# A change to a kernel

A Trainium2 kernel in raw Bass. Each change is traced through the code before it is run; then its result is given, and at the end why.

## The inputs

From the reference program:

~~~python
kernel_name = 'mk_gnn_resnorm_d4_gnn_r32_1c2ccd'
~~~

The reference program's inputs, by name, type and shape:

~~~text
x: float32 [50000, 64]
src: int32 [50000]
dst: int32 [50000]
edge_type_8: int32 [50000]
edge_weight1: float32 [50000, 1]
L1_gnn_W: float32 [8, 64, 64]
L2_gnn_eW1: float32 [129, 128]
L2_gnn_eb1: float32 [128]
L2_gnn_eW2: float32 [128, 128]
L2_gnn_eb2: float32 [128]
L2_gnn_nW1: float32 [192, 128]
L2_gnn_nb1: float32 [128]
L2_gnn_nW2: float32 [128, 64]
L2_gnn_nb2: float32 [64]
L3_gnn_W1: float32 [64, 64]
L3_gnn_b1: float32 [64]
L3_gnn_W2: float32 [64, 64]
L3_gnn_b2: float32 [64]
L3_gnn_W_emb: float32 [64, 64]
L3_gnn_b_emb: float32 [64]
~~~

## The kernel

This version passes the check below. Parts that the changes do not touch are left out, as marked.

~~~python
import itertools
import numpy as np
import concourse.bass as bass
from concourse import mybir
from contextlib import ExitStack
F32 = mybir.dt.float32
F16 = mybir.dt.float16
BF16 = mybir.dt.bfloat16
I32 = mybir.dt.int32
U16 = mybir.dt.uint16
ALU = mybir.AluOpType
ACT = mybir.ActivationFunctionType
AX = mybir.AxisListType
P = 128
N = 50000
D = 64
HID = 128
REL = 8
QUAD = 4
QUADS = 98
# ... lines 21 to 24 left out
T = QUADS * QUAD
NR = P * T
PADKEY = NR - 1
CH = 28
CHUNKS = T // CH
CROUNDS = CHUNKS // 2
# ... lines 31 to 38 left out
GROUPS = 49
STEPS = GS * GROUPS
BL = 8
BH = 49
# ... lines 43 to 45 left out
UNIT = 28
PARTS = 7
PARTT = T // PARTS
PART = T // QUAD
UQ = UNIT // QUAD
HELD = 128
BATCHES = T // SLOTS
HS = GS // 2
HOTS = 3
AHEAD = 64
XR = 8
XCHUNKS = 7
# ... lines 58 to 63 stand in the diff
    return nc.tensor.matmul(out, a, ident, is_transpose=True, start=True, stop=True)
def clear(nc, sems):
    with nc.Block() as block:
        @block.gpsimd
        def _(pool):
            for s in sems:
                pool.sem_clear(s)
def rounds(eng, count, body, alone=1):
    for i in range(alone):
        body(i, i == 0, False)
# ... lines 74 to 78 left out
def prepare(nc, K, src, dst, rel, ew, x, xp):
    with ExitStack() as ctx:
        def sb(name, shape, dt=F32):
            return ctx.enter_context(nc.sbuf_tensor(f"pre_{name}", shape, dt))
        sems = []
        def sem(name):
            sems.append(ctx.enter_context(nc.semaphore(f"pre_{name}")))
            return sems[-1]
# ... lines 87 to 126 left out
        def _(sp):
            sp.wait_ge(s_padded, 4)
            for n, (_, a, _) in enumerate(lists):
# ... lines 130 to 139 left out
        def _(dve):
            for weights in K["diagonal"]:
                nc.vector.memset(weights, 0.0).then_inc(s_blank, 1)
            for n, (_, _, pad) in enumerate(lists):
# ... lines 144 to 164 left out
            for n, name in enumerate(("src", "dst", "rel", "ew")):
# ... lines 166 to 199 left out
        def _(act):
            act.wait_ge(s_blank, 4)
            for to, of in K["loads"]:
                act.dma_start(to, of).then_inc(s_weights, 16)
# ... lines 204 to 207 left out
class Sorter:
    def __init__(self, nc, K, label, order, name, payload, listing):
        self.nc, self.K, self.label, self.order = nc, K, label, order
# ... lines 211 to 213 left out
    def sem(self, name):
        if name not in self.s:
            self.s[name] = self.K["semaphore"](f"order_{name}")
        return self.s[name]
    def forget(self):
        self.s = {}
    def digits(self, sb):
# ... lines 221 to 225 left out
        self.low16 = sb("low16", [P, T], F16)
    def histogram(self, sb, part_h, part_l, work, p_h, p_j, p_s):
# ... lines 228 to 237 left out
        self.ends = sb("ends", [BH, BL])
        self.starts = sb("starts", [BH, BL])
        self.endi = sb("endi", [BH, BL], I32)
        self.tilei = sb("tilei", [BH, BL], I32)
        self.lastb = sb("lastb", [BH, BL])
        self.groupi = sb("groupi", [BH, 3], I32)
        self.group = sb("group", [BH, 3])
        self.begun = sb("begun", [BH, BL, BATCHES])
        self.done = sb("done", [1, BATCHES])
        self.donei = sb("donei", [1, BATCHES], I32)
# ... lines 248 to 261 stand in the diff
        self.posi = sb("posi", [P, UNIT], I32)
        self.tile = sb("tile", [P, UNIT], I32)
        self.lane = sb("lane", [P, UNIT], I32)
    def step(self, dve, op):
        self.n += 1
        op.then_inc(self.sem("pre"), 1)
        dve.wait_ge(self.sem("pre"), self.n)
    def dve_digits(self, dve):
        nc = self.nc
        self.n = 0
        self.step(dve, nc.vector.tensor_copy(self.lowi[:, :], self.low))
        nc.vector.tensor_copy(self.low16[:, :], self.low).then_inc(self.sem("pre"), 1)
# ... lines 274 to 280 left out
    def hots(self, t0, count, hot_h, hot_l):
        nc, digit = self.nc, self.K["iotab"]
        part = slice(t0, t0 + count)
        nc.vector.tensor_tensor(hot_h, bc(self.bhb[:, part].unsqueeze(2), [P, count, BH]),
                                bc(digit[:, :].unsqueeze(1), [P, count, BH]), ALU.is_equal)
        return nc.vector.tensor_tensor(hot_l, bc(self.blb[:, part].unsqueeze(2), [P, count, BL]),
                                       bc(digit[:, 0:BL].unsqueeze(1), [P, count, BL]), ALU.is_equal)
    def dve_hots(self, dve, c):
# ... lines 289 to 291 left out
        self.hots(c * PARTT, PARTT, self.part_h[r], self.part_l[r]).then_inc(self.sem("onehot"), 1)
    def pe_counts(self, pe, c):
        pe.wait_ge(self.sem("onehot"), c + 1)
# ... lines 295 to 311 left out
        nc, K = self.nc, self.K
# ... lines 313 to 318 left out
        self.nc.tensor.matmul(self.p_s[0:BH, 0:1], self.K["after"][0:BH, 0:BH], self.row[:, :],
                              start=True, stop=True).then_inc(self.sem("base"), 1)
    def dve_starts(self, dve):
        nc, K = self.nc, self.K
# ... lines 323 to 341 left out
        nc, K = self.nc, self.K
# ... lines 343 to 360 left out
        nc, K = self.nc, self.K
# ... lines 362 to 375 left out
    def dve_table(self, dve):
        nc, K, order = self.nc, self.K, self.order
# ... lines 378 to 432 left out
        nc.vector.tensor_tensor(order["table"][:, :], self.within[:, :], order["table"][:, :], ALU.bitwise_or
                                ).then_inc(self.sem("steps"), 1)
    def dve_payload(self, dve):
        nc, K, place = self.nc, self.K, self.place
        other, third, extra = self.payload
        nc.vector.tensor_copy(place[:, :, 0], flat(K[other])).then_inc(self.sem("place"), 1)
        nc.vector.scalar_tensor_tensor(out=place[:, :, 1], in0=self.low, scalar=float(P), in1=self.high,
                                       op0=ALU.mult, op1=ALU.add).then_inc(self.sem("place"), 1)
        if third == "rel":
            nc.vector.scalar_tensor_tensor(out=place[:, :, 2], in0=flat(K["src"]), scalar=float(REL),
                                           in1=flat(K["rel"]), op0=ALU.mult, op1=ALU.add
                                           ).then_inc(self.sem("place"), 1)
        else:
            nc.vector.tensor_copy(place[:, :, 2], flat(K[third])).then_inc(self.sem("place"), 1)
        if extra is None:
# ... lines 448 to 459 stand in the diff
                                                     scalar=self.low[:, t:t + 1], in1=self.K["before"][:, :],
# ... lines 461 to 472 stand in the diff
                                bc(self.unit_low(u).unsqueeze(2), [P, UNIT, 2, BL]), ALU.mult).then_inc(s_pos, 1)
        dve.wait_ge(s_pos, m + 1)
        nc.vector.tensor_reduce(self.first[:, :, :], self.found[:, :, :, :], AX.X, ALU.add).then_inc(s_pos, 1)
        dve.wait_ge(s_pos, m + 2)
        nc.vector.scalar_tensor_tensor(out=self.pos[:, :], in0=self.first[:, :, 0], scalar=256.0,
                                       in1=self.rank[:, part], op0=ALU.mult, op1=ALU.add).then_inc(s_pos, 1)
        dve.wait_ge(s_pos, m + 3)
        nc.vector.tensor_tensor(self.posi[:, :], self.pos[:, :], self.first[:, :, 1], ALU.add).then_inc(s_pos, 1)
        dve.wait_ge(s_pos, m + 4)
        nc.vector.tensor_scalar(self.tile[:, :], self.posi[:, :], 7, None, ALU.logical_shift_right).then_inc(s_pos, 1)
        nc.vector.tensor_scalar(self.lane[:, :], self.posi[:, :], P - 1, None, ALU.bitwise_and).then_inc(s_pos, 1)
        dve.wait_ge(s_pos, m + 6)
        nc.vector.scalar_tensor_tensor(out=self.target[:, part], in0=self.lane[:, :], scalar=float(T),
                                       in1=self.tile[:, :], op0=ALU.mult, op1=ALU.add).then_inc(s_pos, 1)
        dve.wait_ge(s_pos, m + 7)
# ... lines 488 to 501 stand in the diff
            mm = self.nc.tensor.matmul(self.p_ht[q % len(self.p_ht)][0:BH, j, :], self.tile_high(q * QUAD + j), self.K["identb"][:, :],
                                       start=True, stop=True)
        mm.then_inc(self.sem("pht"), 1)
    def pe_lookup(self, pe, q):
        h = q % 2
        u = q // UQ
        pe.wait_ge(self.sem("hott"), q + 1)
        if u >= len(self.p_v) and q % UQ == 0:
            pe.wait_ge(self.sem("pos"), 8 * (u - len(self.p_v)) + 1)
        for j in range(QUAD):
            t = q * QUAD + j
            at = (t % UNIT) * 2 * BL
            mm = self.nc.tensor.matmul(self.p_v[u % len(self.p_v)][:, at:at + 2 * BL], self.hott[h][:, j, :],
                                       self.order["prior16"][:, t, :, :].rearrange("p c l -> p (c l)"),
                                       start=True, stop=True)
        mm.then_inc(self.sem("found"), 1)
    def act_hott(self, act, q):
        h = q % 2
        act.wait_ge(self.sem("pht"), q + 1)
        if q >= 2:
            act.wait_ge(self.sem("found"), q - 1)
        self.nc.scalar.copy(self.hott[h][:, :, :], self.p_ht[q % len(self.p_ht)][0:BH, :, :]).then_inc(self.sem("hott"), 1)
    def pool_put(self, pool, t, s_put, before):
        if t == 0:
            pool.wait_ge(self.sem("place"), 4)
        if t % UNIT == 0:
            pool.wait_ge(self.sem("target"), t // UNIT + 1)
# ... lines 529 to 533 left out
def order_sources(nc, K, sort, x, y):
    with ExitStack() as ctx:
        def sb(name, shape, dt=F32):
            return ctx.enter_context(nc.sbuf_tensor(f"s_{name}", shape, dt))
        def ps(name, shape):
            return ctx.enter_context(nc.psum_tensor(f"s_{name}", shape, F32))
        def sem(name):
            return sort.sem(name)
        HC = CH // 2
        hot_h = sb("hot_h", [P, T, BH], BF16)
        hot_l = sb("hot_l", [P, T, BL], BF16)
        work = sb("work", [P, BL * T])
        hot_high = [sb(f"hot_high{h}", [P, QUAD, P], F16) for h in range(2)]
        hot_low = [sb(f"hot_low{h}", [P, QUAD, T], F16) for h in range(2)]
        NX = 4
        LAG = 2
        xc = [sb(f"xc{h}", [P, HC, D]) for h in range(NX)]
        p_k = [ps(f"p_k{h}", [P, QUAD, P]) for h in range(2)]
        p_ht = [ps(f"p_ht{h}", [P, QUAD, P]) for h in range(2)]
        p_v = [ps(f"p_v{h}", [P, 512]) for h in range(2)]
        p_deg = [ps(f"p_deg{n}", [P, 512]) for n in range(2)]
        parts = [slice(c * PARTT, (c + 1) * PARTT) for c in range(PARTS)]
# ... lines 556 to 562 stand in the diff
        row16 = sb("row16", [9, HID], BF16)
        rows = sb("rows", [9, HID])
        which = sb("which", [9, 3])
        s_bias = sem("bias")
        s_weights = K["semaphore"]("weights")
        s_xp = K["semaphore"]("x_padded")
        sort.p_steps = p_v[0]
        s_hot = sem("hot")
        s_deg = sem("deg")
        s_root = sem("root")
# ... lines 573 to 578 left out
        before = K["landed"]()
# ... lines 580 to 608 left out
        def _(dve):
# ... lines 610 to 628 left out
            for q in range(QUADS):
                sort.dve_rank(dve, q)
                degree_hots(q)
                if (q + 1) % UQ == 0:
                    sort.dve_unit(dve, q // UQ)
# ... lines 634 to 636 left out
            present = sort.rank
            scaled = 0
            for q in range(QUADS):
# ... lines 640 to 648 left out
                if q >= 8 and q % 3 == 2 and scaled < HCHUNKS:
# ... lines 650 to 655 left out
                    nc.vector.tensor_tensor(xc[h][:, :, :], xc[h][:, :, :],
                                            bc(K["dis"][:, c * HC:(c + 1) * HC].unsqueeze(2), [P, HC, D]), ALU.mult
# ... lines 658 to 673 left out
            for parts, to in biases:
# ... lines 675 to 687 left out
                step(nc.vector.tensor_copy(to[:, :, :], bc(kept[:, :].unsqueeze(1), [3, QUAD, D])))
# ... lines 689 to 702 left out
        def _(pe):
# ... lines 704 to 714 left out
            sort.pe_spread(pe, 0)
            for q in range(QUADS):
                if q + 1 < QUADS:
                    sort.pe_spread(pe, q + 1)
                sort.pe_lookup(pe, q)
# ... lines 720 to 724 left out
        def _(act):
            for c in range(PARTS):
                sort.act_counts(act, c)
            for q in range(QUADS):
                sort.act_hott(act, q)
# ... lines 730 to 736 left out
def stair_pass(nc, label, K, order, column, source, sums, fresh=None, sort=None, extra=None, turned=None,
               start=None, scale=None):
    with ExitStack() as ctx:
        def sb(name, shape, dt=F32):
            return ctx.enter_context(nc.sbuf_tensor(f"{label}_{name}", shape, dt))
# ... lines 742 to 744 left out
        def sem(name):
            sems.append(ctx.enter_context(nc.semaphore(f"stair_{name}")))
            return sems[-1]
# ... lines 748 to 753 left out
        spare = [ps(f"spare{n}", [P, 512]) for n in range(3)]
        s_land = K["slots_dma"]
        before = K["landed"]()
# ... lines 757 to 781 left out
        if start is not None:
# ... lines 783 to 785 left out
            begin = start.rearrange("(p t) f -> p (t f)", p=P)
        if turned is not None:
            keyt = sb("keyt", [KS, 7, P], F16)
            s_pkeyt = sem("pkeyt")
            s_keyt = sem("keyt")
            s_turned = sem("turned")
        if extra is not None:
            extrat = sb("extrat", [PART, QUAD, P])
            extra16 = sb("extra16", [PART, QUAD, 3, P], BF16)
            s_parts = sem("parts")
            s_pextra = sem("pextra")
            s_extrat = sem("extrat")
            s_extra = sem("extra")
        if sort is not None:
            sort.digits(sb)
# ... lines 801 to 806 stand in the diff
        @block.gpsimd
        def _(pool):
            if fresh is not None:
                pool.wait_ge(s_index, 1)
            for i in range(T):
                if i >= HELD and i % SLOTS == 0:
                    pool.wait_ge(s_room, (i - HELD) // SLOTS + 1)
                if i >= SLOTS:
                    pool.wait_ge(s_land[i % SLOTS], before + 16 * (i // SLOTS))
                pool.indirect_dma_start(
# ... lines 817 to 820 left out
        def _(sp):
# ... lines 822 to 824 left out
            for b in range(BATCHES):
                if HELD // SLOTS <= b + 1 < BATCHES:
                    used = sp.value_load(order["used"][0:1, b + 1 - HELD // SLOTS:b + 2 - HELD // SLOTS],
                                         min_val=1, max_val=GROUPS)
# ... lines 829 to 833 left out
                if turned is not None and b == 12:
                    sp.wait_ge(s_keyt, 2)
# ... lines 836 to 839 left out
        def _(dve):
            nc.vector.memset(blank[:, :], 0.0).then_inc(s_blank, 1)
            nc.vector.tensor_copy(nodes[:, 0:P], K["iota"][:, 0:P]).then_inc(s_nodes, 1)
            if fresh is not None:
# ... lines 844 to 854 left out
                for half in range(2):
                    dve.wait_ge(s_pkeys, half + 1)
                    part = slice(half * T, (half + 1) * T)
                    nc.vector.scalar_tensor_tensor(out=order["keys"][:, part], in0=order["keys"][:, part],
                                                   scalar=float(-P), in1=spare[1 + half][:, 0:T],
# ... lines 860 to 862 left out
            for g in range(GROUPS):
                if g >= 2:
                    dve.wait_ge(s_group, g - 1)
                nc.vector.tensor_tensor(hot[g % 2][:, :, :], bc(nodes[:, 0:P].unsqueeze(1), [P, GS, P]),
                                        bc(order["keys"][:, g * GS:(g + 1) * GS].unsqueeze(2), [P, GS, P]),
# ... lines 868 to 883 left out
                if turned is not None and g == 2:
                    for half, (a, b) in enumerate(((0, 4), (4, 7))):
                        dve.wait_ge(s_pkeyt, half + 1)
                        nc.vector.tensor_copy(keyt[:, a:b, :], spare[1 + half][0:KS, 0:(b - a) * P].rearrange(
                            "p (k e) -> p k e", e=P)).then_inc(s_keyt, 1)
                if sort is not None:
# ... lines 890 to 893 left out
                    if 6 <= g < 6 + 3 * PARTS and g % 3 == 0:
                        sort.dve_counts(dve, g // 3 - 2)
                    if g == 26:
                        sort.dve_prefix(dve)
                    if g == 28:
                        sort.dve_starts(dve)
                    if g == 30:
                        sort.dve_split(dve)
                    if g == 32:
                        dve.wait_ge(sort.sem("prior"), 1)
# ... lines 904 to 909 stand in the diff
            for r in range(RING):
                mm = nc.tensor.matmul(ring[:, r * 512:(r + 1) * 512], blank[:, 0:P], blank[:, :], start=True, stop=True)
            if start is not None:
                mm.then_inc(s_begun, 1)
            if fresh is not None:
                pe.wait_ge(s_code, 1)
                for c in range(QUAD):
                    mm = flip128(nc, spare[0][0:PART, c * P:(c + 1) * P], code[:, c * PART:(c + 1) * PART],
                                 K["ident"][:, :])
                mm.then_inc(s_pcode, 1)
                pe.wait_ge(s_codet, 1)
                pe.wait_ge(s_chosen, QUAD)
                for half in range(2):
                    for c in range(QUAD):
                        mm = nc.tensor.matmul(spare[1 + half][:, 0:T], codet[:, c, :],
                                              chosen[:, c, half * T:(half + 1) * T], start=c == 0, stop=c == QUAD - 1)
                    mm.then_inc(s_pkeys, 1)
            if extra is not None:
                pe.wait_ge(s_list, 16)
                for c in range(QUAD):
                    mm = flip128(nc, spare[0][0:PART, c * P:(c + 1) * P],
                                 entry.bitcast(F32)[:, c * PART:(c + 1) * PART, 3], K["ident"][:, :])
                mm.then_inc(s_pextra, 1)
            for g in range(GROUPS):
                _, at = nc.values_load_multi_w_load_instructions(
# ... lines 935 to 938 left out
                for k in range(GS):
                    tile = nc.s_assert_within(
                        at[k] & 0xffff, 0, (HELD - 1) * D,
                        skip_runtime_bounds_check_because="the tile is masked to the ring before it is stored")
                    bucket = nc.s_assert_within(
                        at[k] >> 16, 0, (RING * BL - 1) * D,
# ... lines 945 to 948 left out
                mm.then_inc(s_group, 1)
                if turned is not None and g == 1:
                    for half, (a, b) in enumerate(((0, 4), (4, 7))):
                        for k in range(a, b):
                            mm = flip128(nc, spare[1 + half][0:KS, (k - a) * P:(k - a + 1) * P],
                                         order["keys"][:, k * KS:(k + 1) * KS], K["ident"][:, :])
                        mm.then_inc(s_pkeyt, 1)
                if sort is not None:
                    if 4 <= g < 4 + 3 * PARTS and g % 3 == 1:
                        sort.pe_counts(pe, g // 3 - 1)
# ... lines 959 to 965 stand in the diff
                act.wait_ge(s_pcode, 1)
                nc.scalar.copy(codet[:, :, :], spare[0][0:PART, :].rearrange("p (c e) -> p c e", c=QUAD)
                               ).then_inc(s_codet, 1)
            def load_first(b):
                act.dma_start(first[b % RING][:, :], begin[:, b * 512:(b + 1) * 512]).then_inc(s_first[b % RING], 16)
            def begin_bank(b):
                act.wait_ge(s_first[b % RING], 16 * (b // RING + 1))
                nc.scalar.copy(ring[:, b % RING * 512:(b % RING + 1) * 512], first[b % RING][:, :]).then_inc(s_free, 1)
            def bank_out(m):
                r = m % RING
# ... lines 976 to 978 left out
                for k in range(BL):
                    at = r * 512 + k * D
                    nc.scalar.activation(stage[r][:, k * D:(k + 1) * D], ring[:, at:at + D], ACT.Identity,
# ... lines 982 to 994 left out
            if extra is not None:
                act.wait_ge(s_pextra, 1)
                nc.scalar.copy(extrat[:, :, :], spare[0][0:PART, :].rearrange("p (c e) -> p c e", c=QUAD)
# ... lines 998 to 1002 left out
            for m in range(BANKS):
                r = m % RING
                done = act.value_load(order["banks"][0:1, m:m + 1], min_val=1, max_val=GROUPS)
# ... lines 1006 to 1027 left out
def mlp_pass(nc, K, order, source, expanded, keyrows, ews, messages, sums, weights):
    with ExitStack() as ctx:
        def sb(name, shape, dt=F32):
            return ctx.enter_context(nc.sbuf_tensor(f"m_{name}", shape, dt))
# ... lines 1032 to 1034 left out
        def sem(name):
            sems.append(ctx.enter_context(nc.semaphore(f"mlp_{name}")))
            return sems[-1]
# ... lines 1038 to 1060 left out
        before = K["landed"]()
# ... lines 1062 to 1070 left out
        s_held = sem("held")
# ... lines 1072 to 1095 left out
        spread = expanded.rearrange("(p t) f -> p t f", p=P)
        FARS = AHEAD // SLOTS
        kept = messages.rearrange("(p t) f -> p (t f)", p=P)
        to = sums.rearrange("(p t) f -> p (t f)", p=P)
# ... lines 1100 to 1116 left out
        def _(sp):
# ... lines 1118 to 1129 left out
            def spill(c):
                for r in range(SLOTS):
                    sp.wait_ge(s_land[r], before + 16 * (c + 1))
                sp.dma_start(spread[:, c * SLOTS:(c + 1) * SLOTS, D:2 * D],
# ... lines 1134 to 1145 left out
            for g in range(XCHUNKS + 3, GROUPS):
# ... lines 1147 to 1152 left out
            def load_pair(c):
# ... lines 1154 to 1157 left out
                sp.dma_start(pairs[:, r * 1024:(r + 1) * 1024].rearrange("p (t f) -> p t f", f=2 * D),
                             spread[:, c * SLOTS:(c + 1) * SLOTS, :]).then_inc(s_pair[r], 16)
# ... lines 1160 to 1187 left out
            for b in range(BATCHES):
                r = b % WSLOTS
                if b >= WSLOTS:
                    used = sp.value_load(order["used"][0:1, b - WSLOTS:b - WSLOTS + 1], min_val=1, max_val=GROUPS)
# ... lines 1192 to 1195 left out
        def _(dve):
# ... lines 1197 to 1205 left out
            for g in range(GROUPS):
                if g + 1 < GROUPS:
# ... lines 1208 to 1214 left out
            for q in range(QUADS):
# ... lines 1216 to 1218 left out
                nc.vector.tensor_tensor(biased[q % 2].rearrange("p (t f) -> p t f", f=HID), p_2[:, :, :],
                                        bc(weights["b2"][:, :].unsqueeze(1), [P, QUAD, HID]), ALU.add
# ... lines 1221 to 1225 left out
            def one_hots(g):
                if g >= HOTS:
                    dve.wait_ge(s_half, 2 * (g - HOTS) + 2)
                nc.vector.tensor_tensor(hot[g % HOTS][:, :, :], bc(nodes[:, 0:P].unsqueeze(1), [P, GS, P]),
                                        bc(order["keys"][:, g * GS:(g + 1) * GS].unsqueeze(2), [P, GS, P]),
                                        ALU.is_equal).then_inc(s_hot, 1)
            one_hots(0)
            for g in range(GROUPS):
                if g + 1 < GROUPS:
# ... lines 1235 to 1244 left out
        def _(pe):
# ... lines 1246 to 1248 left out
            for g in range(GROUPS):
                _, at = nc.values_load_multi_w_load_instructions(
# ... lines 1251 to 1254 left out
                for k in range(GS):
                    tile = nc.s_assert_within(
                        at[k] & 0xffff, 0, (RING * BL - 1) * D,
                        skip_runtime_bounds_check_because="the tile is masked to the ring before it is stored")
                    bucket = nc.s_assert_within(
                        at[k] >> 16, 0, (T - 1) * D,
# ... lines 1261 to 1265 left out
            def turn(q):
# ... lines 1267 to 1269 left out
                at = q % (2 * XR) * QUAD * P
                for j in range(QUAD):
                    mm = flip128(nc, p_t[:, j * P:(j + 1) * P], pairs[:, at + j * P:at + (j + 1) * P], K["ident"][:, :])
# ... lines 1273 to 1297 left out
            for g in range(GROUPS):
                _, at = nc.values_load_multi_w_load_instructions(
# ... lines 1300 to 1303 left out
                for k in range(GS):
# ... lines 1305 to 1307 left out
                    tile = nc.s_assert_within(
                        at[k] & 0xffff, 0, (WHELD - 1) * HID,
                        skip_runtime_bounds_check_because="the tile is masked to the ring before it is stored")
                    bucket = nc.s_assert_within(
                        at[k] >> 16, 0, (RING * QUAD - 1) * HID,
# ... lines 1313 to 1318 left out
        def _(act):
            act.wait_ge(s_blank, 1)
            act.sem_inc(s_room, RING * BL)
            for b in range(BATCHES):
                r = b % RING
                done = act.value_load(order["used"][0:1, b:b + 1], min_val=1, max_val=GROUPS)
# ... lines 1325 to 1330 left out
                act.dma_start(spread[:, b * SLOTS:(b + 1) * SLOTS, 0:D],
# ... lines 1332 to 1358 left out
            for m in range(QUADS):
                r = m % RING
                done = act.value_load(order["half_banks"][0:1, m // 2, m % 2:m % 2 + 1], min_val=1, max_val=2 * GROUPS)
# ... lines 1362 to 1372 left out
def place_and_relate(nc, K, sort, x, agg, x1, xw, wall):
    with ExitStack() as ctx:
        def sb(name, shape, dt=F32):
            return ctx.enter_context(nc.sbuf_tensor(f"d_{name}", shape, dt))
# ... lines 1377 to 1379 left out
        def sem(name):
            sems.append(ctx.enter_context(nc.semaphore(f"relate_{name}")))
            return sems[-1]
        WIDE = REL * D
        part_h = [sb(f"part_h{r}", [P, UNIT, BH], BF16) for r in range(2)]
        part_l = [sb(f"part_l{r}", [P, UNIT, BL], BF16) for r in range(2)]
# ... lines 1386 to 1391 left out
        mean = sb("mean", [P, CH])
        var = sb("var", [P, CH])
        std = sb("std", [P, CH])
        rstd = sb("rstd", [P, CH])
        xt = [sb(f"xt{h}", [P, 2, P]) for h in range(2)]
        stage = [sb(f"stage{r}", [P, QUAD, WIDE]) for r in range(3)]
        p_k = [ps("p_k", [P, QUAD, P])]
        p_ht = [ps("p_ht", [P, QUAD, P])]
        p_v = [ps("p_v", [P, 512])]
        p_t = ps("p_t", [P, 2, P])
# ... lines 1402 to 1409 stand in the diff
        s_v = sem("v")
        s_value = sem("value")
        s_w = sem("w")
        s_c = sem("c")
        s_sq = sem("sq")
        s_var = sem("var")
        s_std = sem("std")
        s_done = sem("done")
        s_pt = sem("pt")
        s_xt = sem("xt")
# ... lines 1420 to 1423 left out
        before = K["landed"]()
        inner = ctx.enter_context(ExitStack())
        block = inner.enter_context(nc.Block())
        to = xw.rearrange("(p t r) f -> p (t r f)", p=P, r=REL)
        SLOTS_ALL = CHUNKS * UQ
# ... lines 1429 to 1441 left out
        def _(sp):
            def load(c):
# ... lines 1444 to 1446 left out
                for got, of in ((got_x, x), (got_a, agg)):
                    sp.dma_start(got[h][:, :, :].rearrange("p t f -> p (t f)"), chunk_of(of, c)).then_inc(s_in[h], 16)
            load(0)
            load(1)
            for c in range(CHUNKS + 1):
                for n in range(UQ):
                    s = (c - 1) * UQ + n
                    if n == 2 and 1 <= c and c + 1 < CHUNKS:
# ... lines 1455 to 1472 left out
            for h in range(2):
                sp.wait_ge(s_out[h], 16 * (CHUNKS // 2))
        @block.vector
        def _(dve):
            def hots(u):
                if u >= 2:
                    dve.wait_ge(sort.sem("pht"), UQ * (u - 1))
                sort.hots(u * UNIT, UNIT, part_h[u % 2][:, :, :], part_l[u % 2][:, :, :]
                          ).then_inc(sort.sem("onehot"), 1)
            def norm(c, n):
                h = c % 2
                if n == 0:
# ... lines 1485 to 1487 left out
                    nc.vector.tensor_tensor(value[:, :, :], got_a[h][:, :, :],
                                            bc(K["dis"][:, c * CH:(c + 1) * CH].unsqueeze(2), [P, CH, D]), ALU.mult
# ... lines 1490 to 1499 left out
                if n == 3:
# ... lines 1501 to 1503 left out
                    nc.vector.tensor_tensor(cent[:, :, :], value[:, :, :], bc(mean[:, :].unsqueeze(2), [P, CH, D]),
# ... lines 1505 to 1508 left out
                if n == 6:
# ... lines 1510 to 1512 left out
                    if c >= 2:
                        dve.wait_ge(s_pt, UQ * (c - 1))
                        dve.wait_ge(s_out[h], 16 * (c // 2))
                    nc.vector.tensor_tensor(result[h][:, :, :], cent[:, :, :],
                                            bc(rstd[:, :].unsqueeze(2), [P, CH, D]), ALU.mult).then_inc(s_done, 1)
            def evacuate(w):
                if w >= 3:
                    dve.wait_ge(s_store[w % 3], 16 * (w // 3))
                for k in range(by_dve):
                    m = w * QUAD + k
                    dve.wait_ge(s_pw, m + 1)
                    nc.vector.tensor_copy(stage[w % 3][:, k, :], p_w[m % NW][:, :]).then_inc(s_ed, 1)
            sort.dve_digits(dve)
            hots(0)
# ... lines 1527 to 1539 stand in the diff
                        evacuate(s - 1)
            evacuate(SLOTS_ALL - 1)
        @block.tensor
        def _(pe):
            def flips(s):
                c, n = s // UQ, s % UQ
                if n == 0:
                    pe.wait_ge(s_done, c + 1)
                if s >= 1:
                    pe.wait_ge(s_xt, s)
                for k in range(2):
                    t = n * QUAD + 2 * k
                    mm = flip128(nc, p_t[:, k, :], result[c % 2][:, t:t + 2, :].rearrange("p t f -> p (t f)"),
                                 K["ident"][:, :])
                mm.then_inc(s_pt, 1)
            def products(w):
                pe.wait_ge(s_xt, w + 1)
                for k in range(QUAD):
                    m = w * QUAD + k
                    if m >= NW:
                        evacuated(pe, m - NW)
                    half = (k % 2) * D
                    nc.tensor.matmul(p_w[m % NW][:, :], xt[w % 2][half:half + D, k // 2, :], wall[half:half + D, :],
# ... lines 1563 to 1576 stand in the diff
                        products(s - 1)
            products(SLOTS_ALL - 1)
        @block.scalar
        def _(act):
            def evacuate(w):
                if w >= 3:
                    act.wait_ge(s_store[w % 3], 16 * (w // 3))
                for k in range(by_dve, QUAD):
                    m = w * QUAD + k
                    act.wait_ge(s_pw, m + 1)
# ... lines 1587 to 1595 stand in the diff
                            act.wait_ge(s_pw, QUAD * (s - 1))
                        nc.scalar.copy(xt[s % 2][:, :, :], p_t[:, :, :]).then_inc(s_xt, 1)
                    if s >= 1:
                        evacuate(s - 1)
                    if 1 <= c <= CHUNKS and n == 4:
                        act.wait_ge(s_c, c)
                        nc.scalar.activation(sq[:, :, :], cent[:, :, :], ACT.Square).then_inc(s_sq, 1)
                    if 1 <= c <= CHUNKS and n == 5:
                        act.wait_ge(s_var, c)
                        nc.scalar.activation(std[:, :], var[:, :], ACT.Sqrt, scale=1.0 / D, bias=K["eps"][:, 0:1]
# ... lines 1606 to 1610 left out
def node_pass(nc, label, K, kind, ins, outs, weights=None, copy=None, turned=None):
# ... lines 1612 to 1616 left out
    with ExitStack() as ctx:
        def sb(name, shape, dt=F32):
            return ctx.enter_context(nc.sbuf_tensor(f"{label}_{name}", shape, dt))
# ... lines 1620 to 1622 left out
        def sem(name):
            sems.append(ctx.enter_context(nc.semaphore(f"node_{name}")))
            return sems[-1]
# ... lines 1626 to 1628 left out
        got = [[sb(f"in{n}_{h}", [P, CH, w]) for h in range(2)] for n, w in enumerate(widths)]
# ... lines 1630 to 1682 left out
        def _(sp):
            def load(c, h, of, signal):
                for n in of:
# ... lines 1686 to 1689 left out
            def store(c, h):
                sp.wait_ge(s_done, c + 1)
                for n, table in enumerate(outs):
                    of = result[n][h][:, :, :].rearrange("p t f -> p (t f)")
                    if kind != "conv2":
                        sp.dma_start(chunk_of(table, c), of).then_inc(s_out[h], 16)
# ... lines 1696 to 1698 left out
                    sp.dma_start(to[0:112, bass.ds(c * CW, CW)], of[0:112, :]).then_inc(s_out[h], 16)
                    sp.dma_start(to[112:LASTP, bass.ds(c * CW, CW)], of[112:LASTP, :]).then_inc(s_out[h], 16)
                    sp.dma_start(tail.rearrange("(a t) f -> a (t f)", a=1)[:, bass.ds(c * CW, CW)],
                                 of[LASTP:P, :]).then_inc(s_out[h], 16)
                if copy is not None:
                    sp.dma_start(chunk_of(copy, c), of).then_inc(s_out[h], 16)
# ... lines 1705 to 1731 left out
            store(CHUNKS - 1, 1)
            if turned is not None:
                for h in range(2):
                    store_turned(CHUNKS - 2 + h, h)
# ... lines 1736 to 1747 left out
        def _(dve):
            def scale_of(name, c):
                return bc(K[name][:, bass.ds(c * CH, CH)].unsqueeze(2), [P, CH, D])
# ... lines 1751 to 1754 left out
            def center(c, h, first):
# ... lines 1756 to 1758 left out
                nc.vector.tensor_tensor(cent[h][:, :, :], value[h][:, :, :],
                                        bc(mean[h][:, :].unsqueeze(2), [P, CH, D]), ALU.subtract).then_inc(s_c, 1)
# ... lines 1761 to 1766 left out
            def norm(c, h, written):
# ... lines 1768 to 1770 left out
                nc.vector.tensor_tensor(result[0][h][:, :, :], cent[h][:, :, :],
                                        bc(rstd[h][:, :].unsqueeze(2), [P, CH, D]), ALU.mult).then_inc(s_x3, 1)
# ... lines 1773 to 1832 left out
            if kind == "norm":
                variance(CHUNKS - 1)
                scale(CHUNKS - 1, 1)
            if kind == "mlp":
                for n in range(NQ):
                    finish(CHUNKS - 1, 1, n, CROUNDS - 1)
        @block.gpsimd
        def _(pool):
            if not normed:
                return
            def body(i, first, last):
                for h in range(2):
# ... lines 1845 to 1861 left out
                    nc.gpsimd.tensor_tensor(result[0][h][:, :, :], cent[h][:, :, :],
                                            bc(rstd[h][:, :].unsqueeze(2), [P, CH, D]), ALU.mult
# ... lines 1864 to 1866 left out
        def _(act):
# ... lines 1868 to 1935 left out
            if dense and normed:
                square(CHUNKS - 1, 1)
                root(CHUNKS - 1)
        @block.tensor
        def _(pe):
# ... lines 1941 to 1989 left out
            def second_product(i, k, first):
# ... lines 1991 to 1996 left out
                if conv:
                    for j in range(0, QUAD, 2):
                        for r, W in enumerate(weights["W"]):
# ... lines 2000 to 2024 left out
def gnn(nc, x, src, dst, rel, ew, W, eW1, eb1, eW2, eb2, nW1, nb1, nW2, nb2, W1, b1, W2, b2, We, be, out):
# ... lines 2026 to 2037 left out
    listing = {n: nc.dram_tensor(f"list_{n}", [NR, 4], I32, kind="Internal").ap() for n in ("S", "D")}
# ... lines 2039 to 2047 left out
    with ExitStack() as ctx:
        def sb(name, shape, dt=F32):
            return ctx.enter_context(nc.sbuf_tensor(name, shape, dt))
        K = {name: sb(name, shape) for name, shape in (
            ("ident", [P, P]), ("before", [P, P]), ("after", [P, P]), ("iota", [P, STEPS]), ("slots", [P, QUAD]),
            ("bucket", [P, BL]), ("ones", [P, T]), ("eps", [P, 1]),
            ("dis", [P, T]), ("dinv", [P, T]), ("zero", [88, 2 * D]))}
# ... lines 2055 to 2059 left out
        K["semaphore"] = semaphore
        K["slots_dma"] = [semaphore(f"slot{r}") for r in range(SLOTS)]
        passes = itertools.count()
        K["landed"] = lambda: 16 * (T // SLOTS) * next(passes)
        K["iota16"] = sb("iota16", [P, T], F16)
        K["iotab"] = sb("iotab", [P, BH], BF16)
        K["ident16"] = sb("ident16", [P, P], F16)
        K["identb"] = sb("identb", [P, P], BF16)
        K["ones16"] = sb("ones16", [P, P], BF16)
        K["batch"] = sb("batch", [P, BATCHES])
        K["ending"] = sb("ending", [1, BATCHES])
# ... lines 2071 to 2077 stand in the diff
        wall = sb("wall", [P, REL * D])
        we1 = sb("we1", [P, HID])
        we1d = sb("we1d", [9, HID])
        we1d16 = sb("we1d16", [9, HID], BF16)
        we2 = sb("we2", [P, HID])
        be1 = sb("be1", [P, 1])
        be2 = sb("be2", [P, HID])
        wnx = sb("wnx", [P, 2, HID])
        wna = sb("wna", [HID, HID])
        wn2 = sb("wn2", [HID, D])
# ... lines 2088 to 2104 left out
                 (be2[:, :], eb2.partition_broadcast(P)), (wnx[0:D, 0, :], nW1[0:D, :]), (wnx[D:P, 1, :], nW1[0:D, :]),
                 (wna[:, :], nW1[D:D + HID, :]), (wn2[:, :], nW2), (bn1[:, :], column(nb1)),
                 (w1[0:D, 0:D], W1), (w1[D:P, D:P], W1), (w2[0:D, 0:D], W2), (w2[D:P, D:P], W2),
                 (wemb[0:D, 0:D], We), (wemb[D:P, D:P], We),
                 (bias["n2"][:, :], nb2.partition_broadcast(3)), (bias["1"][:, :], b1.partition_broadcast(3)),
                 (bias["2"][:, :], b2.partition_broadcast(3)), (bias["emb"][:, :], be.partition_broadcast(3)))
        K["loads"] = loads
        sorting = ctx.enter_context(ExitStack())
        def sorted_by(name, shape, dt=F32):
            return sorting.enter_context(nc.sbuf_tensor(name, shape, dt))
# ... lines 2115 to 2120 stand in the diff
        sorts = {n: Sorter(nc, K, n.lower(), orders[n], key, payload, listing[n])
                 for n, key, payload in (("S", "src", ("dst", "src", "ew")), ("D", "dst", ("src", "rel", None)))}
        order_sources(nc, K, sorts["S"], xp, y0)
        stair_pass(nc, "e0", K, orders["S"], 0, y0, agg0, fresh=listing["S"], sort=sorts["D"], extra=ews, turned=keyrows)
        place_and_relate(nc, K, sorts["D"], xp, agg0, x1, xw, wall)
        sorting.close()
        stair_pass(nc, "e1", K, orders["D"], 2, xw, agg1, fresh=listing["D"], start=x1)
        node_pass(nc, "n2", K, "norm", [agg1], [x2], turned=x2t)
        mlp_pass(nc, K, orders["S"], x2, x2s, keyrows, ews, messages, sums2,
                 weights={"W1": we1, "w1d": we1d16, "W2": we2, "b1": be1, "b2": be2})
# ... lines 2131 to 2156 left out
~~~

## The check

Each version is built for the chip and then run in the instruction-level simulator with its race detector on. The run must end, and the outputs must be finite and agree with the reference within bounds. A version can fail by a data race, a semaphore race, a deadlock, NaN or inf, wrong values, a read of memory that it has not written, or a refusal by the build. The simulator fills memory that was never written with NaN and refuses most reads of bytes that still belong to an earlier tile. The race detector takes semaphore waits and drains, with what follows from them, as order. Queue order serves between TensorE's matmuls and transposes, except in the row-tile case below; on another engine it does not order a compute instruction's write after an earlier compute instruction's read, whatever the distance. It also counts as data races, when nothing orders them, two engines on one PSUM bank and 32-partition quadrant, reads included; two matmuls from different row tiles of one tiling mode into one bank and quadrant; and two Pool instructions in which different Q7 cores both read or both write the same 16 partitions, the cores being counted from each operand's start partition. A wait on an engine's compute instruction covers its earlier compute instructions. Most reads of SBUF or PSUM bytes last written under another tensor's name are refused, padding included.

## Change 1, to the kernel above

~~~diff
--- before.py
+++ after.py
@@ -58,6 +58,10 @@
 KS = STEPS // 7
 WHELD = 64
 WSLOTS = WHELD // SLOTS
+RANKED_AGAIN = 36
+RANKED = tuple(range(3, 32)) + tuple(range(RANKED_AGAIN, GROUPS))
+EARLY_RANKS = 2 * len(RANKED)
+LOOKED = 2
 def bc(ap, shape):
     return ap.to_broadcast(shape)
 def flip128(nc, out, a, ident):
@@ -248,14 +252,19 @@
         self.clipped = sb("clipped", [1, STEPS], I32)
         self.within = sb("within", [1, STEPS], I32)
         self.steps_i = sb("steps_i", [1, STEPS])
-    def placing(self, sb, tile_high, unit_low, p_k, p_ht, p_v):
+    def ranking(self, sb, p_k, held=None):
+        self.p_k = p_k
+        if held is None:
+            self.rank = sb("rank", [P, T])
+        else:
+            self.rank = held[:, :]
+        self.scratch = sb("scratch", [P, 2, QUAD, P], BF16)
+    def placing(self, sb, tile_high, unit_low, p_ht, p_v):
         self.tile_high, self.unit_low = tile_high, unit_low
-        self.p_k, self.p_ht, self.p_v = p_k, p_ht, p_v
+        self.p_ht, self.p_v = p_ht, p_v
         self.place = sb("place", [P, T, 4], I32)
         self.target = sb("target", [P, T], I32)
-        self.rank = sb("rank", [P, T])
         self.hott = [sb(f"hott{h}", [BH, QUAD, P], BF16) for h in range(2)]
-        self.scratch = sb("scratch", [P, 2, QUAD, P], BF16)
         self.found = sb("found", [P, UNIT, 2, BL])
         self.first = sb("first", [P, UNIT, 2])
         self.pos = sb("pos", [P, UNIT])
@@ -448,12 +457,13 @@
             nc.vector.memset(place[:, :, 3], 0).then_inc(self.sem("place"), 1)
         else:
             nc.vector.tensor_copy(place.bitcast(F32)[:, :, 3], flat(K[extra])).then_inc(self.sem("place"), 1)
-    def dve_rank(self, dve, q):
-        h = q % 2
-        of = self.p_k[q % len(self.p_k)]
-        dve.wait_ge(self.sem("spread"), q + 1)
-        if q >= 2:
-            dve.wait_ge(self.sem("rank"), q - 1)
+    def dve_rank(self, dve, q, begin=0):
+        i = q - begin
+        h = i % 2
+        of = self.p_k[i % len(self.p_k)]
+        dve.wait_ge(self.sem("spread"), i + 1)
+        if i >= 2:
+            dve.wait_ge(self.sem("rank"), i - 1)
         for j in range(QUAD):
             t = q * QUAD + j
             op = self.nc.vector.scalar_tensor_tensor(out=self.scratch[:, h, j, :], in0=of[:, j, :],
@@ -461,12 +471,13 @@
                                                      op0=ALU.is_equal, op1=ALU.mult,
                                                      accum_out=self.rank[:, t:t + 1])
         op.then_inc(self.sem("rank"), 1)
-    def dve_unit(self, dve, u):
+    def dve_unit(self, dve, u, begin=0):
         nc = self.nc
         s_pos = self.sem("pos")
         part = slice(u * UNIT, (u + 1) * UNIT)
         m = 8 * u
-        dve.wait_ge(self.sem("rank"), UQ * (u + 1))
+        if UQ * (u + 1) > begin:
+            dve.wait_ge(self.sem("rank"), UQ * (u + 1) - begin)
         dve.wait_ge(self.sem("found"), UQ * (u + 1))
         nc.vector.tensor_tensor(self.found[:, :, :, :],
                                 self.p_v[u % len(self.p_v)][:, 0:UNIT * 2 * BL].rearrange("p (t c l) -> p t c l", c=2, l=BL),
@@ -488,14 +499,19 @@
         nc.vector.sem_inc(s_pos, 1)
         nc.vector.sem_inc(self.sem("target"), 1)
     def pe_spread(self, pe, q):
+        self.pe_keys(pe, q)
+        self.pe_hots(pe, q)
+    def pe_keys(self, pe, q, begin=0):
         n = len(self.p_k)
-        if q >= n:
-            pe.wait_ge(self.sem("rank"), q - n + 1)
+        i = q - begin
+        if i >= n:
+            pe.wait_ge(self.sem("rank"), i - n + 1)
         for j in range(QUAD):
             t = q * QUAD + j
-            mm = self.nc.tensor.matmul(self.p_k[q % n][:, j, :], bc(self.low16[:, t:t + 1], [P, P]),
+            mm = self.nc.tensor.matmul(self.p_k[i % n][:, j, :], bc(self.low16[:, t:t + 1], [P, P]),
                                        self.K["ident16"][:, :], start=True, stop=True)
         mm.then_inc(self.sem("spread"), 1)
+    def pe_hots(self, pe, q):
         if q >= len(self.p_ht):
             pe.wait_ge(self.sem("hott"), q - len(self.p_ht) + 1)
         for j in range(QUAD):
@@ -556,7 +572,8 @@
         sort.digits(sb)
         sort.histogram(sb, [hot_h[:, part, :] for part in parts], [hot_l[:, part, :] for part in parts], work,
                        p_v, [p[:, :, :].rearrange("p a b -> p (a b)") for p in p_k], p_deg[0])
-        sort.placing(sb, lambda t: hot_h[:, t, :], lambda u: hot_l[:, u * UNIT:(u + 1) * UNIT, :], p_k, p_ht, p_v)
+        sort.ranking(sb, p_k)
+        sort.placing(sb, lambda t: hot_h[:, t, :], lambda u: hot_l[:, u * UNIT:(u + 1) * UNIT, :], p_ht, p_v)
         degree = sb("degree", [P, T])
         part16 = sb("part16", [3, D], BF16)
         kept = sb("kept", [3, D])
@@ -801,6 +818,9 @@
             sort.histogram(sb, [sb(f"part_h{r}", [P, PARTT, BH], BF16)[:, :, :] for r in range(2)],
                            [sb(f"part_l{r}", [P, PARTT, BL], BF16)[:, :, :] for r in range(2)], work,
                            spare[0:1], spare[1:3], spare[0])
+            sort.ranking(sb, [spare[1 + h][:, :].rearrange("p (j e) -> p j e", e=P) for h in range(2)],
+                         K["rank_dst"])
+            ranked = {g: (2 * i, 2 * i + 1) for i, g in enumerate(RANKED)}
         inner = ctx.enter_context(ExitStack())
         block = inner.enter_context(nc.Block())
         to = sums.rearrange("(p t) f -> p (t f)", p=P)
@@ -904,6 +924,11 @@
                         sort.dve_passed(dve)
                     if g == 35:
                         sort.dve_table(dve)
+                    for q in ranked.get(g - 1, ()):
+                        sort.dve_rank(dve, q)
+            if sort is not None:
+                for q in ranked.get(GROUPS - 1, ()):
+                    sort.dve_rank(dve, q)
         @block.tensor
         def _(pe):
             pe.wait_ge(s_blank, 1)
@@ -959,7 +984,14 @@
                     if g == 26:
                         sort.pe_base(pe)
                     if g == 33:
+                        pe.wait_ge(sort.sem("rank"), 2 * sum(r < 33 for r in RANKED))
                         sort.pe_steps(pe)
+                    if g == RANKED[0]:
+                        pe.wait_ge(s_keyt, 2)
+                    if g == RANKED_AGAIN:
+                        pe.wait_ge(sort.sem("steps"), 1)
+                    for q in ranked.get(g, ()):
+                        sort.pe_keys(pe, q)
         @block.scalar
         def _(act):
             if fresh is not None:
@@ -1402,8 +1434,11 @@
         NW = 4
         p_w = [ps(f"p_w{r}", [P, WIDE]) for r in range(NW)]
         sort.digits(sb)
+        sort.ranking(sb, p_k, K["rank_dst"])
         sort.placing(sb, lambda t: part_h[t // UNIT % 2][:, t % UNIT, :], lambda u: part_l[u % 2][:, :, :],
-                     p_k, p_ht, p_v)
+                     p_ht, p_v)
+        unit_at = {(UQ * (u + 1) + LOOKED - 1) // LOOKED + 1: u for u in range(CHUNKS)}
+        hots_at = {UQ * u // LOOKED - 2: u for u in range(1, CHUNKS)}
         s_in = [sem(f"in{h}") for h in range(2)]
         s_out = [sem(f"out{h}") for h in range(2)]
         s_store = [sem(f"store{r}") for r in range(3)]
@@ -1527,13 +1562,14 @@
             sort.dve_payload(dve)
             for c in range(CHUNKS + 2):
                 for n in range(UQ):
-                    s = (c - 2) * UQ + n
-                    if c < CHUNKS:
-                        sort.dve_rank(dve, c * UQ + n)
-                    if n == 0 and 1 <= c <= CHUNKS:
-                        sort.dve_unit(dve, c - 1)
-                    if n == 2 and c + 1 < CHUNKS:
-                        hots(c + 1)
+                    at = c * UQ + n
+                    s = at - 2 * UQ
+                    if EARLY_RANKS + at < QUADS:
+                        sort.dve_rank(dve, EARLY_RANKS + at, EARLY_RANKS)
+                    if at in unit_at:
+                        sort.dve_unit(dve, unit_at[at], EARLY_RANKS)
+                    if at in hots_at:
+                        hots(hots_at[at])
                     if 1 <= c <= CHUNKS:
                         norm(c - 1, n)
                     if s >= 1:
@@ -1563,14 +1599,17 @@
                                      start=True, stop=True).then_inc(s_pw, 1)
             for c in range(CHUNKS + 2):
                 for n in range(UQ):
-                    q = c * UQ + n
-                    s = (c - 2) * UQ + n
-                    if c < CHUNKS:
-                        if n == 0:
-                            pe.wait_ge(sort.sem("onehot"), c + 1)
-                        sort.pe_spread(pe, q)
-                    if 1 <= q <= QUADS:
-                        sort.pe_lookup(pe, q - 1)
+                    at = c * UQ + n
+                    s = at - 2 * UQ
+                    if EARLY_RANKS + at < QUADS:
+                        sort.pe_keys(pe, EARLY_RANKS + at, EARLY_RANKS)
+                    for q in range(LOOKED * at, LOOKED * (at + 1)):
+                        if q < QUADS:
+                            if q % UQ == 0:
+                                pe.wait_ge(sort.sem("onehot"), q // UQ + 1)
+                            sort.pe_hots(pe, q)
+                        if 1 <= q <= QUADS:
+                            sort.pe_lookup(pe, q - 1)
                     if s >= 0:
                         flips(s)
                     if s >= 1:
@@ -1587,9 +1626,11 @@
                     nc.scalar.copy(stage[w % 3][:, k, :], p_w[m % NW][:, :]).then_inc(s_ea, 1)
             for c in range(CHUNKS + 2):
                 for n in range(UQ):
-                    s = (c - 2) * UQ + n
-                    if c < CHUNKS:
-                        sort.act_hott(act, c * UQ + n)
+                    at = c * UQ + n
+                    s = at - 2 * UQ
+                    for q in range(LOOKED * at, LOOKED * (at + 1)):
+                        if q < QUADS:
+                            sort.act_hott(act, q)
                     if s >= 0:
                         act.wait_ge(s_pt, s + 1)
                         if s >= 2:
@@ -2071,7 +2112,7 @@
         orders = {n: {"index": {c: sb(f"index_{n}{c}", [P, T], I32) for c in columns},
                       "used": sb(f"used_{n}", [1, 64], U16), "keys": sb(f"keys_{n}", [P, STEPS]),
                       "table": sb(f"table_{n}", [1, STEPS], I32), "gates": sb(f"gates_{n}", [1, GROUPS, 2], U16), "banks": sb(f"banks_{n}", [1, 64], U16)}
-                  for n, columns in (("S", (0, 2)), ("D", (0, 2)))}
+                  for n, columns in (("S", (0,)), ("D", (0, 2)))}
         orders["S"]["halves"] = sb("halves", [1, 2 * GROUPS, 2], U16)
         orders["S"]["half_banks"] = sb("half_banks", [1, BANKS, 2], U16)
         orders["S"]["expand"] = sb("expand", [1, STEPS], I32)
@@ -2115,6 +2156,7 @@
         for name in ("src", "dst", "rel", "ew", "high_src", "low_src", "high_dst", "low_dst"):
             K[name] = sorted_by(name, [P, QUAD, QUADS])
         prior16 = sorted_by("prior16", [BH, T, 2, BL], BF16)
+        K["rank_dst"] = sorted_by("rank_dst", [P, T])
         for order in orders.values():
             order["prior16"] = prior16
         prepare(nc, K, src, dst, rel, ew, x, xp)
~~~

### Trace

1. Hunks, in order.
 - Constants: `RANKED` = 3..31 (29 groups) plus 36..48 (13 groups) = 42 groups, `EARLY_RANKS` = 84, `LOOKED` = 2.
 - `ranking` is split from `placing`: it sets `p_k`, `rank` (own tensor or `held`) and `scratch`.
 - `dve_rank`, `dve_unit`: a `begin` offset shifts the "spread" and "rank" counts.
 - `pe_spread` becomes `pe_keys` (p_k, low16, ident16) plus `pe_hots` (p_ht).
 - order_sources: calls both halves.
 - stair_pass: `scratch`, p_k = spare[1], spare[2]; ranks 0..83 on DVE, keys on PE, three new PE waits.
 - place_and_relate: ranks 84..97, two lookups per step, `unit_at`, `hots_at`; PE and ACT loops rewritten.
 - `index_S2` goes, `rank_dst` arrives (both [P, T], 1568 bytes).

2. Space and names. During e0, `scratch` adds 2*4*128*2 = 2048 bytes, while `rank_dst` and `index_S2` cancel. In place_and_relate the own `rank` goes, so use falls by 1568. The total cannot be formed. `ranked` exists only when `sort` is given, and its uses sit under `sort is not None`, so e1 does not meet it. Readers of `order["index"]` for S column 2 are left out; e0 passes column 0. No printed line asks for column 2 of S.

3. order_sources uses `begin=0`, so i = q and all counts match the old ones. `pe_spread` still does keys, then hots. No change of behaviour.

4. stair_pass counts. At g = 3 PE issues keys 0 and 1; DVE runs `dve_rank` 0 and 1 in its iteration 4. At g = 4 `pe_keys(2)` waits rank >= 1 and `pe_keys(3)` waits rank >= 2, both supplied by DVE iteration 4, which starts on group 2's `s_group` count of 3. At g = 31 the keys are 56 and 57, ranked in DVE iteration 32, so rank reaches 58. PE at g = 33 waits `2 * sum(r < 33 ...)` = 58: met. At g = 48 keys 82 and 83 are ranked after the loop. No circle here.

5. Do the banks spare[1] and spare[2] clash with other users? The keyt copies by DVE at g = 2 are covered by `pe.wait_ge(s_keyt, 2)` at g = 3. `p_j` is also spare[1:3]; its users are left out, though the gap 32..35 and the rank-58 wait bracket `pe_steps`. At g = 36 PE waits `steps`, incremented by the final printed op of `dve_table`. Nothing printed contradicts this.

6. Who writes e0's low16 before PE reads it at g = 3? The place of `dve_digits` in the DVE loop lies in lines 890-893, left out. This stays undecided; it depends on whether the digits precede the hot of group 3.

7. place_and_relate, PE, at = 0. The tensor function goes straight from `def flips`, `def products` to the loop; line numbers 1542 to 1563 leave no room for a hidden wait. The first instructions come from `sort.pe_keys(pe, EARLY_RANKS + at, EARLY_RANKS)` with q = 84, i = 0. Inside, `if i >= n` is 0 >= 1, false, so there is no wait. Then come four matmuls whose operand is `bc(self.low16[:, t:t + 1], [P, P])`, t = 336..339.

8. Which low16 is that? `sort.digits(sb)` in this pass rebinds it to a new tensor under the prefix `d_`. Its writer is `nc.vector.tensor_copy(self.low16[:, :], self.low)` in `dve_digits`, called inside this same block on DVE, after a first `step` that copies `lowi` and waits for it. So e0's low16 gives no cover.

9. What ordered this in the old code? `pe.wait_ge(sort.sem("onehot"), c + 1)` at n == 0 stood before `sort.pe_spread(pe, q)`; onehot comes from `hots(0)`, after `dve_digits`, and a wait on a DVE instruction covers earlier ones. The new code keeps that wait, but inside the q loop, after `pe_keys`. The Trainium skill's architecture page says engines run in parallel and synchronize only through semaphores. PE therefore starts at block entry, while DVE is still on the `lowi` copy of 392 elements.

10. So the matmul of key 84 reads d_low16 before its write. Those bytes are unwritten, or last written under an earlier pass's tensor name, since d_ tensors were allocated after e0's were released. Either is refused at the read. The same pair, PE read and later DVE write, is also an unordered data race, but it can be seen as such only once the write comes.

11. Second place: lookups against units. p_v has one bank, so `pe_lookup` at q = 35 (u = 5) waits pos >= 8*4 + 1 = 33, the first op of unit 4. This lookup is issued for loop q = 36, at = 18. `unit_at` puts unit 4 at (35 + 1)//2 + 1 = 19. DVE iteration 18 has s = 4 and ends with `evacuate(3)`, which waits s_pw >= 13 (if `by_dve`, left out, is at least 1). products(3) stands in PE iteration 18, after the blocked lookup; products(2) has given only 12.

12. The circle: PE 18 waits for DVE 19, and DVE 18 waits for PE 18. Earlier units escape: unit 3 is at 15 and lookup 28 at 14, where s = 0 and no evacuate runs. In the old code the unit of chunk c - 1 stood at 7c and the lookup of 7c at 7c + 1, so there was no circle. This is a hang, but well after at = 0.

13. Remaining places. `dve_unit(13, 84)`: UQ*14 = 98 > 84, so it waits rank >= 14, the count of late ranks. Unit 11 has 84 > 84 false and skips the wait; its ranks came in e0. This rests on "rank" and "spread" being cleared between passes, in lines left out; `dve_digits` resetting `self.n` to 0 needs the same of "pre". ACT copies hott in the same order as pe_hots.

14. Weighing. The earliest fault is the read of low16 at at = 0 of place_and_relate, with no wait between PE and the DVE copy. The hang at step 18 lies behind it, and the data race on the same bytes shows itself only at the later write. The forecast is a refused read of memory not yet written under its name, with the race and the hang as alternatives.

Verdict before the run: it reads memory that it has not written, or goes out of bounds (chance of passing: 4 in 100).

### Result

The version read memory that it had not written, or went out of bounds.

~~~text
RuntimeError: Attempt to read data for sbuf tensor d_low16 (id: 207) accessed memory that's potentially conflicting with
  - e0_part_h1 (line 758, 
~~~

## Trying a fix

Steps 7 to 10 found it: `d_low16` is read at key 84 while its bytes still belong to `e0_part_h1`; the message is cut there. `pe_keys` needs the `onehot` wait first. Steps 11 and 12 show the circle, mended by placing each unit one step earlier.

~~~diff
--- before.py
+++ after.py
@@ -1438,5 +1438,5 @@
         sort.placing(sb, lambda t: part_h[t // UNIT % 2][:, t % UNIT, :], lambda u: part_l[u % 2][:, :, :],
                      p_ht, p_v)
-        unit_at = {(UQ * (u + 1) + LOOKED - 1) // LOOKED + 1: u for u in range(CHUNKS)}
+        unit_at = {(UQ * (u + 1) + LOOKED - 1) // LOOKED: u for u in range(CHUNKS)}
         hots_at = {UQ * u // LOOKED - 2: u for u in range(1, CHUNKS)}
         s_in = [sem(f"in{h}") for h in range(2)]
@@ -1603,4 +1603,6 @@
                     s = at - 2 * UQ
                     if EARLY_RANKS + at < QUADS:
+                        if at == 0:
+                            pe.wait_ge(sort.sem("onehot"), 1)
                         sort.pe_keys(pe, EARLY_RANKS + at, EARLY_RANKS)
                     for q in range(LOOKED * at, LOOKED * (at + 1)):
~~~

`hots(0)` follows `dve_digits`, so `onehot` at 1 covers the write of `low16`. Unit 4 moves to step 18, ahead of `evacuate(3)`; its lookups end in step 17. Unit 3 needs lookup 27, issued in step 14 before lookup 28 blocks. Each `hots(u)` still follows unit u - 2. No space is added. The left-out `norm` waits, the store waits and the hidden tail of the run remain the risk. Chance of passing: 83 in 100.

The patched version passed the check.

The run confirms that both edits together pass in the simulator (not run on a chip). The patch cures the read. It gives up the overlap of key 84 with `hots(0)`; a wait of `pre` >= 2 at the same place would likely do with less order. Naming steps 11 and 12 for the circle of the trace for the circle misses an earlier one, at steps 4 and 5 of the pass's loop, which the same `unit_at` edit removes. That hunk was not tested alone.

## Why change 1 failed

The rule is in the Trainium skill's architecture page: engines synchronize only through semaphores, so PE's first read of a tensor newly bound in the pass needs a wait that covers its writer. Before the change, `pe.wait_ge(sort.sem("onehot"), c + 1)` stood before `sort.pe_spread(pe, q)` and gave that cover. A chip would be harmed too: the matmuls could take stale bytes and give wrong ranks (not run).

The trace in hindsight. The forecast before the first run was right. Steps 7 to 10 decided it. Step 12 is false where it says that earlier units escape. Lookup 7 stands in PE step 4 and needs pos >= 1, from unit 0 in DVE step 5. There `dve_rank` (i = 5) comes first and needs spread >= 6, from keys in PE step 5, behind lookup 7. So a hang stood at loop steps 4 and 5 already. Units 1 and 2 do not escape either: lookups 14 and 21 stand in PE steps 7 and 11, and the units in DVE steps 8 and 12, behind ranks whose keys PE has not issued. What step 12 says of unit 3 holds.

The waits that steps 11 and 12 count at step 18 are right, though that hang is not the first, given `by_dve` of at least 1 (left out). No run reached either hang. The patched version lacks both: `unit_at` puts unit 0 at 4 and unit 4 at 18. In DVE step 4, `dve_rank` (i = 4) needs spread >= 5, from keys that PE step 4 issues before lookup 7. In DVE step 18, unit 4 comes before `evacuate(3)`.

Steps 2, 5, 6 and 13 left doubts on unprinted lines: space, users of `spare`, the place of `dve_digits` in e0, and semaphore clearing. The patch touches none of these, and its pass settles them for the simulator.

To carry over. When a combined producer step is split and one half is moved ahead of a loop that holds the wait, check which wait now stands before that half's first read, above all when its tensor is newly allocated in that pass.
